# Segment-row broadcasts of both graph layers: larger spreads, two buffers per layer in place of four shared ones, and a new home for the second layer's buffers

A Trainium2 kernel in raw Bass, reviewed for correctness before it was run.

## The reference

~~~python
import numpy as np
import jax
import jax.numpy as jnp
def _softmax(x, axis=-1):
    return jax.nn.softmax(x, axis=axis)
def _gelu(x):
    return jax.nn.gelu(x, approximate=True)
def _silu(x):
    return jax.nn.silu(x)
def _sigmoid(x):
    return jax.nn.sigmoid(x)
def _layernorm(x, axis=-1, eps=1e-05):
    m = jnp.mean(x, axis=axis, keepdims=True)
    v = jnp.var(x, axis=axis, keepdims=True)
    return (x - m) / jnp.sqrt(v + eps)
def _scatter_add(tgt, idx, src, axis=0):
    return tgt.at[idx].add(src)
def _segment_sum(src, seg, n):
    return jax.ops.segment_sum(src, seg, n)
kernel_name = 'mk_gnn_preln_d2_gnn_r64_c96231'
def setup_inputs(seed: int=0):
    np.random.seed(seed)
    _w = jnp.asarray
    def _rec_inputs():
        import jax
        import jax.numpy as jnp
        _gk = jax.random.key(seed)
        x = -0.0003713 + 1 * jax.random.normal(jax.random.fold_in(_gk, 1), (3125, 64), jnp.float32)
        _s = jax.random.randint(jax.random.fold_in(_gk, 2), (25000,), 0, 3125, jnp.int32)
        _d = jax.random.randint(jax.random.fold_in(_gk, 3), (25000,), 0, 3125, jnp.int32)
        _loop = jnp.arange(3125, dtype=jnp.int32)
        src = jnp.concatenate([_s, _d, _loop])
        dst = jnp.concatenate([_d, _s, _loop])
        _o = jnp.argsort(dst, stable=True)
        src = src[_o]
        dst = dst[_o]
        edge_attr_8 = 0.000196303 + 1.00016 * jax.random.normal(jax.random.fold_in(_gk, 11), (53125, 8), jnp.float32)
        return (x, src, dst, edge_attr_8)
    x, src, dst, edge_attr_8 = _rec_inputs()
    def _L0_gnn_setup():
        import jax, jax.numpy as jnp
        import numpy as np
        E = 3125
        M = 50000
        IN_DIM = 64
        EMBED = 64
        H = 8
        D = EMBED // H
        def _segment_softmax(logits, index, num_segments):
            seg_max = jax.ops.segment_max(logits, index, num_segments=num_segments)
            seg_max = jnp.where(jnp.isfinite(seg_max), seg_max, 0.0)
            ex = jnp.exp(logits - seg_max[index])
            seg_sum = jax.ops.segment_sum(ex, index, num_segments=num_segments)
            return ex / (seg_sum[index] + 1e-16)
        key = jax.random.key(seed)
        ks = jax.random.split(key, 12)
        s = 1.0 / np.sqrt(IN_DIM)
        inp = {'edge_features': jax.random.normal(ks[0], (E, IN_DIM), dtype=jnp.float32), 'e2e': jax.random.randint(ks[1], (2, M), 0, E, dtype=jnp.int32), 'attn_bias': jax.random.normal(ks[2], (M, H), dtype=jnp.float32), 'Wq': jax.random.uniform(ks[3], (IN_DIM, EMBED), jnp.float32, -s, s), 'bq': jax.random.uniform(ks[4], (EMBED,), jnp.float32, -s, s), 'Wk': jax.random.uniform(ks[5], (IN_DIM, EMBED), jnp.float32, -s, s), 'bk': jax.random.uniform(ks[6], (EMBED,), jnp.float32, -s, s), 'Wv': jax.random.uniform(ks[7], (IN_DIM, EMBED), jnp.float32, -s, s), 'bv': jax.random.uniform(ks[8], (EMBED,), jnp.float32, -s, s), 'Wo': jax.random.uniform(ks[9], (EMBED, EMBED), jnp.float32, -s, s), 'bo': jax.random.uniform(ks[10], (EMBED,), jnp.float32, -s, s)}
        return inp
    _L0_gnn_all = _L0_gnn_setup()
    _L0_gnn_in = {k: v for k, v in _L0_gnn_all.items() if k in ('Wq', 'bq', 'Wk', 'bk', 'Wv', 'bv', 'Wo', 'bo')}
    del _L0_gnn_all
    def _L1_gnn_setup():
        import jax, jax.numpy as jnp
        import numpy as np
        N_NODES = 25000
        N_EDGES = 6250
        D_IN = 64
        D_MODEL = 128
        D_OUT = 64
        N_HEADS = 4
        N_LAYERS = 2
        def _layer_norm(x, scale, bias, eps=1e-06):
            mu = jnp.mean(x, axis=-1, keepdims=True)
            var = jnp.var(x, axis=-1, keepdims=True)
            return (x - mu) * jax.lax.rsqrt(var + eps) * scale + bias
        def _gt_layer(embeds, edge_index, qT, kT, vT, ln_scale, ln_bias):
            rows, cols = (edge_index[0], edge_index[1])
            nvar = embeds.shape[0]
            hd = D_MODEL // N_HEADS
            row_e = embeds[rows]
            col_e = embeds[cols]
            q = (row_e @ qT).reshape(-1, N_HEADS, hd)
            k = (col_e @ kT).reshape(-1, N_HEADS, hd)
            v = (col_e @ vT).reshape(-1, N_HEADS, hd)
            att = jnp.clip(jnp.einsum('ehd,ehd->eh', q, k), -10.0, 10.0)
            exp_att = jnp.exp(att)
            att_norm = jax.ops.segment_sum(exp_att, rows, num_segments=nvar)[rows]
            att = exp_att / (att_norm + 1e-08)
            res = (att[..., None] * v).reshape(-1, D_MODEL)
            agg = jax.ops.segment_sum(res, rows, num_segments=nvar)
            out = agg + embeds
            return _layer_norm(out, ln_scale, ln_bias)
        key = jax.random.key(seed)
        ks = jax.random.split(key, 12)
        glorot = jax.nn.initializers.glorot_uniform()
        inp = {'graph_node': jax.random.normal(ks[0], (N_NODES, D_IN), dtype=jnp.float32), 'edge_index': jax.random.randint(ks[1], (2, N_EDGES), 0, N_NODES, dtype=jnp.int64) if jax.config.jax_enable_x64 else jax.random.randint(ks[1], (2, N_EDGES), 0, N_NODES, dtype=jnp.int32), 'W_P_w': glorot(ks[2], (D_IN, D_MODEL), jnp.float32), 'W_P_b': jnp.zeros((D_MODEL,), jnp.float32), 'W_pos': jax.random.uniform(ks[3], (1, D_MODEL), jnp.float32, -0.02, 0.02), 'qT': glorot(ks[4], (N_LAYERS, D_MODEL, D_MODEL), jnp.float32), 'kT': glorot(ks[5], (N_LAYERS, D_MODEL, D_MODEL), jnp.float32), 'vT': glorot(ks[6], (N_LAYERS, D_MODEL, D_MODEL), jnp.float32), 'ln_scale': jnp.ones((N_LAYERS, D_MODEL), jnp.float32), 'ln_bias': jnp.zeros((N_LAYERS, D_MODEL), jnp.float32), 'inv_w': glorot(ks[7], (D_MODEL, D_OUT), jnp.float32), 'inv_b': jnp.zeros((D_OUT,), jnp.float32)}
        return inp
    _L1_gnn_all = _L1_gnn_setup()
    _L1_gnn_in = {k: v for k, v in _L1_gnn_all.items() if k in ('W_P_w', 'W_P_b', 'W_pos', 'qT', 'kT', 'vT', 'ln_scale', 'ln_bias', 'inv_w', 'inv_b')}
    del _L1_gnn_all
    return {'x': x, 'src': src, 'dst': dst, 'edge_attr_8': edge_attr_8, 'L0_gnn_Wq': _L0_gnn_in['Wq'], 'L0_gnn_bq': _L0_gnn_in['bq'], 'L0_gnn_Wk': _L0_gnn_in['Wk'], 'L0_gnn_bk': _L0_gnn_in['bk'], 'L0_gnn_Wv': _L0_gnn_in['Wv'], 'L0_gnn_bv': _L0_gnn_in['bv'], 'L0_gnn_Wo': _L0_gnn_in['Wo'], 'L0_gnn_bo': _L0_gnn_in['bo'], 'L1_gnn_W_P_w': _L1_gnn_in['W_P_w'], 'L1_gnn_W_P_b': _L1_gnn_in['W_P_b'], 'L1_gnn_W_pos': _L1_gnn_in['W_pos'], 'L1_gnn_qT': _L1_gnn_in['qT'], 'L1_gnn_kT': _L1_gnn_in['kT'], 'L1_gnn_vT': _L1_gnn_in['vT'], 'L1_gnn_ln_scale': _L1_gnn_in['ln_scale'], 'L1_gnn_ln_bias': _L1_gnn_in['ln_bias'], 'L1_gnn_inv_w': _L1_gnn_in['inv_w'], 'L1_gnn_inv_b': _L1_gnn_in['inv_b']}
def reference(x, src, dst, edge_attr_8, L0_gnn_Wq, L0_gnn_bq, L0_gnn_Wk, L0_gnn_bk, L0_gnn_Wv, L0_gnn_bv, L0_gnn_Wo, L0_gnn_bo, L1_gnn_W_P_w, L1_gnn_W_P_b, L1_gnn_W_pos, L1_gnn_qT, L1_gnn_kT, L1_gnn_vT, L1_gnn_ln_scale, L1_gnn_ln_bias, L1_gnn_inv_w, L1_gnn_inv_b):
    import jax
    import jax.numpy as jnp
    def _L0_gnn_ref(edge_features, e2e, attn_bias, Wq, bq, Wk, bk, Wv, bv, Wo, bo):
        import jax, jax.numpy as jnp
        import numpy as np
        E = 3125
        M = 50000
        IN_DIM = 64
        EMBED = 64
        H = 8
        D = EMBED // H
        def _segment_softmax(logits, index, num_segments):
            seg_max = jax.ops.segment_max(logits, index, num_segments=num_segments)
            seg_max = jnp.where(jnp.isfinite(seg_max), seg_max, 0.0)
            ex = jnp.exp(logits - seg_max[index])
            seg_sum = jax.ops.segment_sum(ex, index, num_segments=num_segments)
            return ex / (seg_sum[index] + 1e-16)
        src_e, dst_e = (e2e[0], e2e[1])
        scale = D ** (-0.5)
        q = (edge_features @ Wq + bq).reshape(E, H, D)
        k = (edge_features @ Wk + bk).reshape(E, H, D)
        v = (edge_features @ Wv + bv).reshape(E, H, D)
        q_dst = q[dst_e]
        k_src = k[src_e]
        logits = jnp.sum(q_dst * k_src, axis=-1) * scale
        logits = logits + attn_bias
        attn = _segment_softmax(logits, dst_e, E)
        msg = v[src_e] * attn[..., None]
        out = jax.ops.segment_sum(msg, dst_e, num_segments=E)
        out = out.reshape(E, EMBED)
        return out @ Wo + bo
    def _L1_gnn_ref(graph_node, edge_index, W_P_w, W_P_b, W_pos, qT, kT, vT, ln_scale, ln_bias, inv_w, inv_b):
        import jax, jax.numpy as jnp
        import numpy as np
        N_NODES = 25000
        N_EDGES = 6250
        D_IN = 64
        D_MODEL = 128
        D_OUT = 64
        N_HEADS = 4
        N_LAYERS = 2
        def _layer_norm(x, scale, bias, eps=1e-06):
            mu = jnp.mean(x, axis=-1, keepdims=True)
            var = jnp.var(x, axis=-1, keepdims=True)
            return (x - mu) * jax.lax.rsqrt(var + eps) * scale + bias
        def _gt_layer(embeds, edge_index, qT, kT, vT, ln_scale, ln_bias):
            rows, cols = (edge_index[0], edge_index[1])
            nvar = embeds.shape[0]
            hd = D_MODEL // N_HEADS
            row_e = embeds[rows]
            col_e = embeds[cols]
            q = (row_e @ qT).reshape(-1, N_HEADS, hd)
            k = (col_e @ kT).reshape(-1, N_HEADS, hd)
            v = (col_e @ vT).reshape(-1, N_HEADS, hd)
            att = jnp.clip(jnp.einsum('ehd,ehd->eh', q, k), -10.0, 10.0)
            exp_att = jnp.exp(att)
            att_norm = jax.ops.segment_sum(exp_att, rows, num_segments=nvar)[rows]
            att = exp_att / (att_norm + 1e-08)
            res = (att[..., None] * v).reshape(-1, D_MODEL)
            agg = jax.ops.segment_sum(res, rows, num_segments=nvar)
            out = agg + embeds
            return _layer_norm(out, ln_scale, ln_bias)
        embeds = graph_node @ W_P_w + W_P_b + W_pos
        for l in range(N_LAYERS):
            embeds = _gt_layer(embeds, edge_index, qT[l], kT[l], vT[l], ln_scale[l], ln_bias[l])
        return embeds @ inv_w + inv_b
    edge_index = jnp.stack([src, dst])
    h = jnp.maximum(_layernorm(x, axis=-1), 0.0)
    x = x + _L0_gnn_ref(h, edge_index, edge_attr_8, L0_gnn_Wq, L0_gnn_bq, L0_gnn_Wk, L0_gnn_bk, L0_gnn_Wv, L0_gnn_bv, L0_gnn_Wo, L0_gnn_bo)
    h = jnp.maximum(_layernorm(x, axis=-1), 0.0)
    x = x + _L1_gnn_ref(h, edge_index, L1_gnn_W_P_w, L1_gnn_W_P_b, L1_gnn_W_pos, L1_gnn_qT, L1_gnn_kT, L1_gnn_vT, L1_gnn_ln_scale, L1_gnn_ln_bias, L1_gnn_inv_w, L1_gnn_inv_b)
    return x
_drawn_inputs = setup_inputs
def setup_inputs(seed=0):
    import zlib
    import numpy as np
    out = dict(_drawn_inputs(seed))
    spreads = {'L1_gnn_W_P_b': (0.0, 0.1),
     'L1_gnn_ln_scale': (1.0, 0.2),
     'L1_gnn_ln_bias': (0.0, 0.1),
     'L1_gnn_inv_b': (0.0, 0.1)}
    factors = {'L0_gnn_Wq': 6.327,
     'L0_gnn_bq': 8.0,
     'L0_gnn_Wk': 5.882,
     'L0_gnn_bk': 8.0,
     'L1_gnn_W_pos': 3.035}
    for name, (base, spread) in spreads.items():
        noise = np.random.default_rng([zlib.crc32(name.encode()), seed]).standard_normal(out[name].shape)
        drawn = base * np.exp(spread * noise) if base else spread * noise
        out[name] = jnp.asarray(drawn.astype(out[name].dtype))
    for name, factor in factors.items():
        out[name] = (out[name] * factor).astype(out[name].dtype)
    return out
~~~

## The kernel before

This version passed the check below.

Parts that the change does not touch are left out, as marked.

~~~python
import itertools
from contextlib import ExitStack
import concourse.bass as bass
from concourse import mybir
P = 128
N = 3125
E = 53125
D0, H0 = 64, 8
DM, H1 = 128, 4
LAYERS = 2
NB = -(-N // P)
NPAD = NB * P
TG = 4
SLOTS = 4
RING = 10
HI = 32
W0P = 2 + H0
VW0 = 96
PB = 512 // VW0
NP = -(-NB // PB)
BIG = 1.0e38
CB = 4
EC = -(-E // P)
TAIL = E - (EC - 1) * P
EG = 4
NEG = EC // EG
QUAD = 4
SIZES = [1, 1, 2, 2, 3] + [QUAD] * 23 + [2, 1]
ENDS = list(itertools.accumulate(SIZES))
NQ = len(SIZES)
T = 440
NG = T // TG
BC = 8
FAR = -1000
WHOLE = 1.5 * 2 ** 23
CLAMPED = "the vector engine clamps the block numbers to the last block"
PC = EC // 4
STEPS = 3
CG = EC // EG
INV = 2
FREE = 68
HEAD = 8
AHEAD = 4
LATE = 72
LOW = 2048
C = -(-NB // CB)
OWN = [(c, range(c * CB, min(c * CB + CB, NB))) for c in range(C)]
FIRST = [OWN[C - 1]] + OWN[:C - 1]
assert (2 + AHEAD) * EG * P // 2 <= (NP - 1) * T
assert NB % CB == 1 and N % P and ENDS[-1] == NEG and NPAD - N < P
assert T * P + P > E + NB * (P - 1) and T % BC == 0 and BC % TG == 0
assert EC % 4 == 0 and PC % EG == 0 and T * (LOW - 1) < 1 << 24 and NPAD * P < LOW * LOW and T <= 512
def turned_groups(g):
    per, first = 4 * (2 * NB + 1) // STEPS // 4, 4 * NG // 4
    at = lambda n: min(CG, max(0, (n - per) * CG // (first - per - 3)))
    return range(at(g), at(g + 1))
assert turned_groups(NG - 4).stop == CG and 4 <= INV * EG // 2
assert all(m // (PC // EG) < (g + 1) * STEPS // (2 * NB + 1) for g in range(NG) for m in turned_groups(g))
def build(nc, x, src, dst, edge_attr, wq, bq, wk, bk, wv, bv, wo, bo, wp, wpb, wpos, qT, kT, vT,
          ln_scale, ln_bias, inv_w, inv_b, out):
    f32, i32, f16, bf16 = mybir.dt.float32, mybir.dt.int32, mybir.dt.float16, mybir.dt.bfloat16
    ALU = mybir.AluOpType
    ACT = mybir.ActivationFunctionType
    AX = mybir.AxisListType
    ds = bass.ds
    ctx = ExitStack()
    with ctx:
        def sb(name, shape, dt=f32):
            return ctx.enter_context(nc.sbuf_tensor(name, shape, dt))
        def dram(name, shape, dt=f32):
            return nc.dram_tensor(name, shape, dt, kind="Internal").ap()
        def sem(name):
            return ctx.enter_context(nc.semaphore(name))
        def sems(name, n):
            return [sem(f"{name}{k}") for k in range(n)]
        sorted_d = dram("sorted_d", [P * T, W0P])
        segT0_d = dram("segT0_d", [T, P], bf16)
        segT1_d = dram("segT1_d", [T, P], bf16)
        kv0_d = dram("kv0_d", [NPAD, 2 * D0])
        kv1_d = [dram(f"kv1_{l}_d", [NPAD, 2 * DM]) for l in range(LAYERS)]
# ... lines 81 to 88 left out
        ones16 = sb("ones16", [P, P], f16)
        node = sb("node", [P, 1])
        S0 = sb("S0", [P, T, W0P])
        rows0 = sb("rows0", [P, EC], i32)
        gate0 = sb("gate0", [P, T + 1])
# ... lines 94 to 104 left out
        arena = sb("arena", [P, T * D0 + 256])
        work = sb("work", [P, 5632])
        def taker(tensor, taken):
            at = [taken]
            def take(*shape, dt=f32):
                size = 1
                for n in shape:
                    size *= n
                words = size if dt in (f32, i32) else -(-size // 2)
                ap = tensor[:, at[0]:at[0] + words]
                at[0] += words
                if dt is not f32:
                    ap = ap.bitcast(dt)[:, 0:size]
                if len(shape) == 2:
                    ap = ap.rearrange("p (a b) -> p a b", a=shape[0])
                if len(shape) == 3:
                    ap = ap.rearrange("p (a b c) -> p a b c", a=shape[0], b=shape[1])
                return ap
            return take
        take = taker(arena, 18944)
        src1, dst1 = take(EC, dt=i32), take(EC, dt=i32)
        digit_i = take(EC, dt=i32)
        khi, klo = take(EC, dt=f16), take(EC, dt=f16)
        keyc = take(EC)
        A16 = take(2, EG, HI, dt=f16)
        B16 = take(2, EG, P, dt=f16)
        AT = take(2, EG, P)[0:HI]
        diag = take(2 * EG, P, dt=f16)
        zeros16 = take(P, dt=f16)
        Hs = take(2, P + 3)[0:HI]
        more = take(2 * QUAD * EG * 3).rearrange("p (q c k) -> p q c k", q=2, k=3)
# ... lines 136 to 139 left out
        look = take(4)[0:HI]
        tiles_i = take(2, dt=i32)[0:HI, 0:1]
        tiles_f, ends0 = (take(1)[0:HI] for _ in range(2))
        ge0_all = take(T)
# ... lines 144 to 148 left out
        near16, low16 = near_low[:, 0:2, :, :], near_low[:, 2:2 + AHEAD, :, :]
        high16 = take(AHEAD, EG, HI, dt=f16)
        attr = work[:, P:P + EC * H0].rearrange("p (a b) -> p a b", a=EC)
        kvst = attr.rearrange("p a b -> p (a b)")[:, 0:NB * 2 * D0].rearrange("p (a b) -> p a b", a=NB)
        take = taker(arena, 0)
        hs_early, sq_early = take(NB, D0), take(NB, D0)
        take = taker(arena, FREE * TG * D0)
        blk_f = take(EC, dt=f16)
        tot1, cnt1, end1, base1, ge1 = take(NB), take(NB), take(NB), take(NB), take(T)[0:NB]
        cnt1_i = take(NB, dt=i32)
        sel1, endp1 = take(NB)[0:NB], take(2)[0:NB, 0:1]
        word_i = take(EC, dt=i32)
        A1 = take(NB, EC, dt=f16)
        M1 = take(NB, PC)
        place1 = take(EC, dt=i32)
        place_f = take(EC)
        ones1 = take(PC)
        digit1 = take(PC, dt=i32)
        values = arena[:, 0:T * D0].rearrange("p (t c) -> p t c", c=D0)
        segT = arena[:, T * D0:T * D0 + 256].bitcast(bf16).rearrange("p (a e) -> p a e", a=4)[0:T // 4]
        take = taker(arena, 0)
        emb = take(NB, DM)
        res = take(NB, DM)
        embT = take(2, CB * P)
        stats = take(2, CB, 6)
        moments = take(NB, 2)
        qkv = take(NB, 3 * DM)
        hs, sq = take(NB, D0), take(NB, D0)
        more_kv = [take(TG, 2 * DM) for _ in range(RING - SLOTS)]
        diff = work[:, 0:P]
        take = taker(work, 0)
        RT = take(2, TG * P)
        segb = take(4, BC * P, dt=bf16)
        prod = take(2, TG, DM)
        vw = take(3, TG, DM)
        take = taker(work, 2 * TG * P)
        bwd = take(H0 + 1, T + 2)
        take = taker(work, 2 * TG * P + 4 * BC * P // 2 + 2 * TG * DM)
        vw0 = take(2, TG, VW0)
        take = taker(work, 2 * TG * P + 4 * BC * P // 2 + 2 * TG * DM)
        lanes = take(2 * INV, EG, P, dt=f16)
        xs = sb("xs", [P, NB, D0])
        mean = sb("mean", [P, NB])
        var = sb("var", [P, NB])
        W0 = sb("W0", [D0 + 1, 3 * D0])
        Wo = sb("Wo", [D0 + 1, D0])
        Wp = sb("Wp", [D0 + 2, DM])
        W1 = sb("W1", [P, LAYERS, 3, DM])
        lns = sb("lns", [P, LAYERS])
        lnb = sb("lnb", [P, LAYERS])
        lns_bc = sb("lns_bc", [P, DM])
        lnb_bc = sb("lnb_bc", [P, DM])
        invw = sb("invw", [P, D0])
        invb = sb("invb", [P, D0])
        eps = sb("eps", [P, 1])
        kv = sb("kv", [P, SLOTS, TG, 2 * DM])
        ring = [kv[:, n, :, :] for n in range(SLOTS)] + more_kv
        kv_flat = kv[:, :, :, :].rearrange("p a b c -> p (a b c)")
        hT = kv_flat[0:D0 + 2, 0:NPAD]
        near = SLOTS * TG * 2 * D0
        kv_near = kv_flat[:, 0:near].rearrange("p (a b c) -> p a b c", a=SLOTS, b=TG)
        take = taker(kv_flat, near)
        stairs = take(INV, EG, T, dt=f16)
        take = taker(kv_flat, near)
        turned = [take(T) for _ in range(4)]
        fwd = kv_flat[:, 0:(H0 + 1) * (T + 2)].rearrange("p (h t) -> p h t", h=H0 + 1)
        R = sb("R", [P, SLOTS, TG, P])
        chunks = R[:, :, :, :].rearrange("p a b c -> p (a b c)")
        q0 = chunks[:, 0:NB * D0].rearrange("p (a b) -> p a b", a=NB)
        iota_t = chunks[:, NB * D0:NB * D0 + T]
        take = taker(chunks, 0)
        chunk_f, chunk_b = take(H0 + 1, NB), take(H0 + 1, NB)
        meets, whole = take(NB), take(NB)
        meets_h, whole_h = take(H0, NB), take(H0, NB)
        CH = NB * H0 // 2
        carry = take(2, 2, P)[0:CH]
        link = take(2, P)[0:CH]
        lines = work[0:CH, 0:8 * P].rearrange("p (k a e) -> p k a e", k=4, a=2)
        red = sb("red", [P, 2, TG * H0])
        wts = sb("wts", [P, 3, TG, H1])
        rden = sb("rden", [P, NB, H0])
        PS = ctx.enter_context(nc.psum_tensor("PS", [P, 8 * 512], f32))
# ... lines 231 to 292 left out
        s_gate = sem("s_gate")
        s_RT0 = sem("s_RT0")
        s_qe0 = sem("s_qe0")
        s_prod0 = sem("s_prod0")
# ... lines 297 to 327 left out
        s_tab1 = sem("s_tab1")
        s_clear = sem("s_clear")
        s_dist1 = sem("s_dist1")
        s_R1 = sem("s_R1")
        s_RT1 = sem("s_RT1")
        s_qe1 = sem("s_qe1")
        s_prod1 = sem("s_prod1")
        s_red1 = sem("s_red1")
        s_clip1 = sem("s_clip1")
        s_exp1 = sem("s_exp1")
        s_vw1 = sem("s_vw1")
        s_sum1 = sem("s_sum1")
        s_num = sem("s_num")
        s_var1 = sem("s_var1")
        s_std1 = sem("s_std1")
        s_y = sem("s_y")
        s_yT = sem("s_yT")
        s_fin = sem("s_fin")
        s_add = sem("s_add")
        s_kv0 = sems("s_kv0_", SLOTS)
        s_kv1 = sems("s_kv1_", RING)
        s_segb0 = sems("s_segb0_", 4)
        s_segb1 = sems("s_segb1_", 4)
        vcount = [0]
        def vstep(ins):
            vcount[0] += 1
            ins.then_inc(s_v, 1)
            nc.vector.wait_ge(s_v, vcount[0])
        def vlag(ins):
            vcount[0] += 1
            ins.then_inc(s_v, 1)
            nc.vector.wait_ge(s_v, vcount[0] - 1)
        def since(eng, semaphore, value):
            if value > 0:
                eng.wait_ge(semaphore, value)
        H = banks[0][0:HI, 0:P]
        KEYS = [banks[2 + n][:, 0:2 * P] for n in range(2)]
        LOOK = [banks[4 + n][:, 0:2 * (P + 3)].rearrange("p (j e) -> p j e", j=2) for n in range(2)]
        ATP = banks[6].bitcast(f16)[0:HI, 0:EG * P].rearrange("p (j e) -> p j e", j=EG)
        STARTS = banks[7][0:HI, 0:1]
        BLOCKS0 = banks[7][:, 0:T]
        SPAN = banks[7][0:1, 480:480 + HI]
        COUNTS, BEFORE = banks[7][:, 0:NB], banks[7][:, 32:32 + NB]
        BLOCKS1 = banks[7][:, 0:T]
        def loads_sync(sp):
            most = (EC - 1) * P
            sp.wait_ge(s_tail, 1)
            for to, at in ((src1, src), (dst1, dst)):
                sp.dma_start(to[:, 0:EC - 1], at[0:most].rearrange("(p t) -> p t", p=P)).then_inc(s_ends, 16)
                sp.dma_start(to[0:TAIL, EC - 1:EC], at[most:E].rearrange("(p t) -> p t", t=1)
                             ).then_inc(s_ends, 16)
            load_x(sp)
# ... lines 380 to 383 left out
            sp.wait_ge(s_pat, 1)
            sp.dma_start(sorted_d.rearrange("(p t) w -> p t w", p=P), S0[:, :, :]).then_inc(s_fill, 16)
        def sorted_sync(sp):
            sp.wait_ge(s_sc0, 16 * EC)
            sp.wait_ge(s_tab0, 16 * C)
            rows = sorted_d.rearrange("(p t) w -> p t w", p=P)
            sp.dma_start(S0[:, 0:HEAD * TG, :], rows[:, 0:HEAD * TG, :]).then_inc(s_head, 16)
            sp.dma_start(S0[:, HEAD * TG:T, :], rows[:, HEAD * TG:T, :]).then_inc(s_S, 16)
        iota_h = iota16[:, 0:HI].unsqueeze(1).to_broadcast([P, EG, HI])
        iota_l = iota16[:, :].unsqueeze(1).to_broadcast([P, EG, P])
        def highs(to, g):
            cols = slice(g * EG, g * EG + EG)
            return nc.vector.tensor_tensor(to, iota_h, khi[:, cols].unsqueeze(2).to_broadcast([P, EG, HI]),
                                           ALU.is_equal)
        def lows(to, g):
            cols = slice(g * EG, g * EG + EG)
            return nc.vector.tensor_tensor(to, iota_l, klo[:, cols].unsqueeze(2).to_broadcast([P, EG, P]),
                                           ALU.is_equal)
        def onehots(g, b):
            highs(A16[:, b, :, :], g)
# ... lines 404 to 412 left out
        def payload_gpsimd(gp):
            gp.wait_ge(s_ends, 64)
            gp.wait_ge(s_attr, 32)
            gp.wait_ge(s_fill, 16)
            nc.gpsimd.tensor_scalar(S0[:, 0:EC, 0:1], dst1.unsqueeze(2), 1.0, None, ALU.add)
            nc.gpsimd.tensor_copy(S0[:, 0:EC, 1:2].bitcast(i32), src1.unsqueeze(2)).then_inc(s_pay, 1)
            nc.gpsimd.tensor_copy(S0[:, 0:EC - 1, 2:W0P], attr[:, 0:EC - 1, :])
            nc.gpsimd.tensor_copy(S0[0:TAIL, EC - 1, 2:W0P], attr[0:TAIL, EC - 1, :]).then_inc(s_paya, 1)
        def sort_vector(dve):
            for g in range(NEG):
# ... lines 423 to 477 left out
        def rows_vector(dve, q):
# ... lines 479 to 487 left out
            vstep(nc.vector.scalar_tensor_tensor(ln, ln, -WHOLE, rest, ALU.add, ALU.mult))
            nc.vector.tensor_tensor(rows0[:, last - n:last], ln, at, ALU.add).then_inc(s_row, 1)
            dve.wait_ge(s_row, q + 1)
        def tables0_vector(dve):
# ... lines 492 to 594 left out
        def scatter0_gpsimd(gp, q):
            gp.wait_ge(s_row, q + 1)
            for c in range((ENDS[q] - SIZES[q]) * EG, ENDS[q] * EG):
                n = P if c < EC - 1 else TAIL
                gp.indirect_dma_start(
                    out=sorted_d, out_offset=bass.IndirectOffsetOnAxis(ap=rows0[0:n, c:c + 1], axis=0),
                    in_=S0[0:n, c, :], in_offset=None).then_inc(s_sc0, 16)
        def scatters_gpsimd(gp):
            gp.wait_ge(s_fill, 16)
# ... lines 604 to 677 left out
        STAIRS = [banks[2 + n][:, 0:T] for n in range(2)]
# ... lines 679 to 722 left out
        def constants_gpsimd(gp):
# ... lines 724 to 733 left out
            gstep(nc.gpsimd.memset(S0[:, :, :], 0.0))
            nc.gpsimd.memset(S0[:, :, 0:1], float(FAR)).then_inc(s_pat, 1)
        def constants_vector(dve):
            nc.vector.memset(ones, 1.0)
# ... lines 738 to 824 left out
        def gather0_gpsimd(gp):
            gp.wait_ge(s_tab0, 16 * C)
            gp.wait_ge(s_head, 16)
            for g in range(NG):
# ... lines 829 to 832 left out
                for j in range(TG):
                    t = g * TG + j
                    gp.indirect_dma_start(
                        out=kv_near[:, g % SLOTS, j, :], out_offset=None, in_=kv0_d,
                        in_offset=bass.IndirectOffsetOnAxis(ap=S0[:, t, 1:2].bitcast(i32), axis=0)
                    ).then_inc(s_kv0[g % SLOTS], 16)
        def seg0_vector(dve):
            dve.wait_ge(s_head, 16)
            dve.wait_ge(s_S, 16)
            nodes = S0[:, :, 0:1].rearrange("p t w -> p (t w)")
            nc.vector.tensor_tensor(seg0[:, :], nodes, blk_bc, ALU.subtract).then_inc(s_seg0, 1)
            dve.wait_ge(s_seg0, 1)
            vstep(nc.vector.tensor_tensor(gate0[:, 1:T], nodes[:, 1:T], nodes[:, 0:T - 1], ALU.is_equal))
            nc.vector.memset(gate0[:, 0:1], -BIG)
            nc.vector.memset(gate0[:, T:T + 1], -BIG)
            nc.vector.tensor_scalar(gate0[:, 1:T], gate0[:, 1:T], 2 * BIG, -BIG, ALU.mult, ALU.add).then_inc(s_gate, 1)
            dve.wait_ge(s_t0, 1)
            nc.vector.tensor_copy(segT, banks[7][0:T // 4, :].rearrange("p (a e) -> p a e", a=4)).then_inc(s_t0s, 1)
        def seg_tensor(pe, seg, ready, turned):
            pe.wait_ge(ready, 1)
            n = T // 4
            for a in range(4):
                done = nc.tensor.transpose(banks[7][0:n, a * P:(a + 1) * P], seg[:, a * n:(a + 1) * n],
                                           ident[:, :])
            done.then_inc(turned, 1)
        def seg0_sync(sp):
            sp.wait_ge(s_t0s, 1)
            sp.dma_start(segT0_d.rearrange("(a p) e -> p a e", a=4), segT).then_inc(s_t0d, 16)
            sp.wait_ge(s_t0d, 16)
        def spread0_sync(sp):
            for u in range(T // BC):
                since(sp, s_RT0, (u - 3) * (BC // TG))
                sp.dma_start(segb[:, u % 4, :], segT0_d[u * BC:(u + 1) * BC, :].rearrange("t e -> (t e)")
                             .partition_broadcast(P)).then_inc(s_segb0[u % 4], 16)
        def a_vector(dve):
            def one_hot_t(g):
                u = g // (BC // TG)
                dve.wait_ge(s_segb0[u % 4], 16 * (u // 4 + 1))
                since(dve, s_qe0, g - 1)
                at = (g % (BC // TG)) * TG * P
                nc.vector.tensor_scalar(RT[:, g % 2, :], segb[:, u % 4, at:at + TG * P], node[:, 0:1], None,
                                        ALU.is_equal).then_inc(s_RT0, 1)
            one_hot_t(0)
            dve.wait_ge(s_span, 1)
            load_spans()
            for g in range(NG):
                if g + 1 < NG:
                    one_hot_t(g + 1)
                dve.wait_ge(s_kv0[g % SLOTS], 16 * TG * (g // SLOTS + 1))
                dve.wait_ge(s_qe0, g + 1)
                since(dve, s_red0, g - 1)
                nc.vector.tensor_tensor(prod[:, g % 2, :, 0:D0], kv_near[:, g % SLOTS, :, 0:D0],
                                        banks[g % 2][:, 0:TG * D0].rearrange("p (j c) -> p j c", j=TG),
                                        ALU.mult).then_inc(s_prod0, 1)
                dve.wait_ge(s_prod0, g + 1)
                since(dve, s_lg0, g - 1)
                nc.vector.tensor_reduce(red[:, g % 2, :].rearrange("p (j h) -> p j h", j=TG),
                                        prod[:, g % 2, :, 0:D0].rearrange("p j (h d) -> p j h d", h=H0),
                                        AX.X, ALU.add).then_inc(s_red0, 1)
                dve.wait_ge(s_red0, g + 1)
                at = S0[:, g * TG:(g + 1) * TG, 2:W0P]
                nc.vector.scalar_tensor_tensor(
                    at, red[:, g % 2, :].rearrange("p (j h) -> p j h", j=TG), (D0 // H0) ** -0.5, at,
                    ALU.mult, ALU.add).then_inc(s_lg0, 1)
                for n in range(g * STEPS, min((g + 1) * STEPS, 4 * (2 * NB + 1))):
                    group_step(dve, n // (2 * NB + 1), n % (2 * NB + 1))
                for m in turned_groups(g):
# ... lines 900 to 902 left out
        def load_tensor(table, g, most):
            _, got = nc.values_load_multi_w_load_instructions(
                table[:, g * TG:(g + 1) * TG], min_val=0, max_val=most, engines=[mybir.EngineType.PE],
                skip_runtime_bounds_check_because=CLAMPED)
            return got
        def a_tensor(pe):
            table = q0[:, :, :].rearrange("p b c -> p (b c)")
            for g in range(NG):
                blocks = load_tensor(blk0, g, NB - 1)
                pe.wait_ge(s_RT0, g + 1)
                since(pe, s_prod0, g - 1)
                for j in range(TG):
                    done = nc.tensor.matmul(banks[g % 2][:, j * D0:(j + 1) * D0], RT[:, g % 2, j * P:(j + 1) * P],
                                            table[:, ds(blocks[j] * D0, D0)], start=True, stop=True)
                done.then_inc(s_qe0, 1)
# ... lines 918 to 927 left out
        LGT = S0[:, :, 2:W0P].rearrange("p t h -> p h t")
# ... lines 929 to 933 left out
        def runs(source_f, source_b):
            for h in range(H0):
                nc.vector.tensor_tensor_scan(fwd[:, h, 1:T + 1], gate0[:, 0:T], source_f[:, h, :], -BIG, ALU.min,
                                             ALU.max)
                done = nc.vector.tensor_tensor_scan(bwd[:, h, T:0:-1], gate0[:, T:0:-1], source_b[:, h, ::-1], -BIG,
                                                    ALU.min, ALU.max)
            vstep(done)
        def max_vector(dve):
# ... lines 942 to 944 left out
            for n in range(2):
                nc.vector.memset(banks[n], 0.0)
            nodes = S0[:, :, 0:1].rearrange("p t w -> p w t")
            for line in (fwd, bwd):
                nc.vector.tensor_copy(line[:, H0:H0 + 1, 1:T + 1], nodes)
# ... lines 950 to 981 left out
            nc.vector.tensor_tensor(carry[:, 1, :, 0:P - 1], joined[:, :, 1:P], first_b[:, :, 1:P],
                                    ALU.min).then_inc(s_carry, 1)
            dve.wait_ge(s_carries, 1)
            into = banks[5][:, 0:2 * NB * H0].rearrange("p (k h b) -> p k h b", k=2, h=H0)
# ... lines 986 to 1015 left out
        def max_scalar(act):
# ... lines 1017 to 1022 left out
            at = S0[:, :, 2:W0P]
            nc.scalar.activation(at, at, ACT.Exp).then_inc(s_ex, 1)
            act.wait_ge(s_ex, 1)
        def b_vector(dve):
            dve.wait_ge(s_ex, 1)
            vstep(nc.vector.memset(vw0[:, :, :, D0 + H0:VW0], 0.0))
            for g in range(NG):
                since(dve, s_sum0, g - SLOTS + 1)
                for j in range(TG):
                    t = g * TG + j
                    done = nc.vector.tensor_scalar(R[:, g % SLOTS, j, :], iota[:, :], seg0[:, t:t + 1], None,
                                                   ALU.is_equal)
                done.then_inc(s_R0, 1)
                since(dve, s_sum0, g - 1)
                nc.vector.tensor_tensor(
                    vw0[:, g % 2, :, 0:D0].rearrange("p j (h d) -> p j h d", h=H0),
                    values[:, g * TG:(g + 1) * TG, :].rearrange("p j (h d) -> p j h d", h=H0),
                    S0[:, g * TG:(g + 1) * TG, 2:W0P].unsqueeze(3).to_broadcast([P, TG, H0, D0 // H0]),
                    ALU.mult).then_inc(s_vw0, 1)
        def b_scalar(act):
            for g in range(NG):
                since(act, s_sum0, g - 1)
                nc.scalar.copy(vw0[:, g % 2, :, D0:D0 + H0], S0[:, g * TG:(g + 1) * TG, 2:W0P]).then_inc(s_wb, 1)
        def b_tensor(pe):
            pe.wait_ge(s_clear0, 1)
# ... lines 1048 to 1056 left out
        PARTS = [(banks[n][:, 0:(min(n * PB + PB, NB) - n * PB) * VW0].rearrange("p (b c) -> p b c", c=VW0),
                  n * PB, min(n * PB + PB, NB)) for n in range(NP)]
        def out0_vector(dve):
            dve.wait_ge(s_sum0, NG)
            for sums, lo, hi in PARTS:
                done = nc.vector.tensor_scalar(rden[:, lo:hi, :], sums[:, :, D0:D0 + H0], 1e-16, None, ALU.add)
            vstep(done)
            flat = rden[:, :, :].rearrange("p b h -> p (b h)")
            vstep(nc.vector.reciprocal(flat, flat))
            for sums, lo, hi in PARTS:
                done = nc.vector.tensor_tensor(
                    hs[:, lo:hi, :].rearrange("p b (h d) -> p b h d", h=H0),
                    sums[:, :, 0:D0].rearrange("p b (h d) -> p b h d", h=H0),
                    rden[:, lo:hi, :].unsqueeze(3).to_broadcast([P, hi - lo, H0, D0 // H0]), ALU.mult)
            done.then_inc(s_hn, 1)
            for g in range(4):
                lo, hi = g * 7, min(g * 7 + 7, NB)
                dve.wait_ge(s_o, g + 1)
                vstep(nc.vector.tensor_tensor(
                    xs[:, lo:hi, :], xs[:, lo:hi, :],
                    banks[g][:, 0:(hi - lo) * D0].rearrange("p (b c) -> p b c", c=D0), ALU.add))
        def ones_gpsimd(gp):
            gp.wait_ge(s_shift, 1)
            nc.gpsimd.memset(hT[D0:D0 + 2, :], 1.0).then_inc(s_rows, 1)
        def out_tensor(pe):
            pe.wait_ge(s_rows, 1)
            for g in range(4):
                for b in range(g * 7, min(g * 7 + 7, NB)):
                    done = nc.tensor.matmul(banks[g][:, (b % 7) * D0:(b % 7 + 1) * D0],
                                            hT[0:D0 + 1, b * P:(b + 1) * P], Wo[:, :], start=True, stop=True)
                done.then_inc(s_o, 1)
        def seg1_vector(dve):
            dve.wait_ge(s_S1, 1)
            nc.vector.tensor_copy(seg1, S1[:, :, 0:1].rearrange("p t w -> p (t w)")).then_inc(s_seg1, 1)
            dve.wait_ge(s_t1, 1)
            nc.vector.tensor_copy(segT, banks[7][0:T // 4, :].rearrange("p (a e) -> p a e", a=4)).then_inc(s_t1s, 1)
        def seg1_sync(sp):
            sp.wait_ge(s_t1s, 1)
            sp.dma_start(segT1_d.rearrange("(a p) e -> p a e", a=4), segT).then_inc(s_t1d, 16)
            sp.wait_ge(s_t1d, 16)
        def spread1_sync(sp, l, parts):
            for u in parts:
                n = u + l * (T // BC)
                if n >= 4:
                    sp.wait_ge(s_RT1, (n - 3) * (BC // TG))
                sp.dma_start(segb[:, n % 4, :], segT1_d[u * BC:(u + 1) * BC, :].rearrange("t e -> (t e)")
                             .partition_broadcast(P)).then_inc(s_segb1[n % 4], 16)
        def tables1_sync(sp, l):
            ready = l * NB
            for c, own in (FIRST if l else OWN):
                ready += len(own)
                sp.wait_ge(s_qkv, ready)
                sp.dma_start(kv1_d[l][own[0] * P:(own[-1] + 1) * P].rearrange("(b p) c -> p b c", p=P),
                             qkv[:, own[0]:own[-1] + 1, DM:3 * DM]).then_inc(s_tab1, 16)
        def embed_tensor(pe):
            for c, own in OWN:
                w = len(own) * P
                lo = c * CB * P
                since(pe, s_eTs, c - 1)
                nc.tensor.matmul(banks[c % 2][:, 0:w], Wp[:, :], hT[:, lo:lo + w], start=True,
                                 stop=True).then_inc(s_eT, 1)
                since(pe, s_en, c - 1)
                for b in own:
                    done = nc.tensor.matmul(banks[2 + c % 2][:, (b % CB) * DM:(b % CB + 1) * DM],
                                            hT[:, b * P:(b + 1) * P], Wp[:, :], start=True, stop=True)
                done.then_inc(s_emb, 1)
                project1_tensor(pe, 0, c, own)
        def project1_tensor(pe, l, c, own):
# ... lines 1125 to 1151 left out
        NUM = PS[:, 0:NB * DM].rearrange("p (b c) -> p b c", c=DM)
        rden1 = rden[:, :, :].rearrange("p b h -> p (b h)")[:, 0:NB * H1]
        rden1_h = rden1.rearrange("p (b h) -> p b h", h=H1)
        DEN = PS[:, NB * DM:NB * (DM + H1)]
        def clear_vector(dve, l):
            dve.wait_ge(s_qkv, (l + 1) * NB)
            for n in range(7):
                done = nc.vector.memset(banks[n], 0.0)
            done.then_inc(s_clear, 1)
        def gather1_gpsimd(gp, l):
            if l == 0:
                gp.wait_ge(s_S1, 1)
            gp.wait_ge(s_tab1, 16 * C * (l + 1))
            for g in range(NG):
                n = l * NG + g
                s = n % RING
                since(gp, s_vw1, n - RING + 1)
                for j in range(TG):
                    t = g * TG + j
                    gp.indirect_dma_start(
                        out=ring[s][:, j, :], out_offset=None, in_=kv1_d[l],
                        in_offset=bass.IndirectOffsetOnAxis(ap=S1[:, t, 1:2], axis=0)).then_inc(s_kv1[s], 16)
        def c_vector(dve, l):
            def one_hot_t(g):
                n = l * NG + g
                if g % (BC // TG) == 0:
                    u = n // (BC // TG)
                    dve.wait_ge(s_segb1[u % 4], 16 * (u // 4 + 1))
                since(dve, s_qe1, n - 1)
                at = (g % (BC // TG)) * TG * P
                nc.vector.tensor_scalar(RT[:, g % 2, :], segb[:, (n // (BC // TG)) % 4, at:at + TG * P],
                                        node[:, 0:1], None, ALU.is_equal).then_inc(s_RT1, 1)
            def logits(g):
                n = l * NG + g
                s = n % RING
                dve.wait_ge(s_kv1[s], 16 * TG * (n // RING + 1))
                dve.wait_ge(s_qe1, n + 1)
                nc.vector.tensor_tensor(prod[:, g % 2, :, :], ring[s][:, :, 0:DM],
                                        banks[7].rearrange("p (j c) -> p j c", j=TG),
                                        ALU.mult).then_inc(s_prod1, 1)
                dve.wait_ge(s_prod1, n + 1)
                since(dve, s_exp1, n - 1)
                nc.vector.tensor_reduce(red[:, g % 2, 0:TG * H1].rearrange("p (j h) -> p j h", j=TG),
                                        prod[:, g % 2, :, :].rearrange("p j (h d) -> p j h d", h=H1),
                                        AX.X, ALU.add).then_inc(s_red1, 1)
                dve.wait_ge(s_red1, n + 1)
                nc.vector.tensor_scalar(red[:, g % 2, 0:TG * H1], red[:, g % 2, 0:TG * H1], -10.0, 10.0,
                                        ALU.max, ALU.min).then_inc(s_clip1, 1)
            def weigh(g):
                n = l * NG + g
                s = n % RING
                dve.wait_ge(s_exp1, n + 1)
                since(dve, s_sum1, n - 2)
# ... lines 1205 to 1243 left out
        def c_tensor(pe, l):
# ... lines 1245 to 1249 left out
            def expand(g):
                n = l * NG + g
                pe.wait_ge(s_RT1, n + 1)
                since(pe, s_prod1, n)
                table = qkv.rearrange("p b c -> p (b c)")
                for j in range(TG):
                    done = nc.tensor.matmul(banks[7][:, j * DM:(j + 1) * DM], RT[:, g % 2, j * P:(j + 1) * P],
                                            table[:, ds(blocks[g % 3][j] * (3 * DM), DM)], start=True, stop=True)
                done.then_inc(s_qe1, 1)
# ... lines 1259 to 1278 left out
        def post_vector(dve, l):
# ... lines 1280 to 1316 left out
            if not last:
                for c, own in OWN:
                    lo, hi = own[0], own[-1] + 1
                    to = [P, hi - lo, DM]
                    dve.wait_ge(s_y, C)
                    vstep(nc.vector.tensor_tensor(emb[:, lo:hi, :], res[:, lo:hi, :],
                                                  lns_bc[:, :].unsqueeze(1).to_broadcast(to), ALU.mult))
                    vstep(nc.vector.tensor_tensor(emb[:, lo:hi, :], emb[:, lo:hi, :],
                                                  lnb_bc[:, :].unsqueeze(1).to_broadcast(to), ALU.add))
        def post_scalar(act, l):
            def std(i, c, own):
                lo, hi = own[0], own[-1] + 1
                act.wait_ge(s_var1, l * C + i + 1)
                nc.scalar.activation(var[:, lo:hi], moments[:, lo:hi, 1], ACT.Sqrt,
                                     bias=eps[:, 0:1]).then_inc(s_std1, 1)
            def features(i, c, own):
# ... lines 1333 to 1373 left out
                    since(pe, s_add, i - 1)
                    for b in own:
                        done = nc.tensor.matmul(banks[6 + i % 2][:, (b % CB) * D0:(b % CB + 1) * D0],
                                                embT[:, i % 2, (b % CB) * P:(b % CB + 1) * P], invw[:, :],
                                                start=True, stop=True)
                    done.then_inc(s_fin, 1)
            for i in range(C + 1):
                if i < C:
                    turn(i, *FIRST[i])
                if i > 0:
                    project(i - 1, *FIRST[i - 1])
        block = ctx.enter_context(nc.Block())
        @block.sync
        def _(sp):
            loads_sync(sp)
            tables0_sync(sp)
            sorted_sync(sp)
            seg0_sync(sp)
            spread0_sync(sp)
            tables1_sync(sp, 0)
            seg1_sync(sp)
            spread1_sync(sp, 0, range(T // BC))
            spread1_sync(sp, 1, range(4))
            tables1_sync(sp, 1)
            spread1_sync(sp, 1, range(4, T // BC))
            for i, (c, own) in enumerate(FIRST):
                sp.wait_ge(s_add, i + 1)
                lo, hi = own[0] * P, min((own[-1] + 1) * P, N)
                if hi % P:
                    sp.dma_start(out[lo:hi], xs[0:hi - lo, own[0], :]).then_inc(s_out, 16)
                else:
                    sp.dma_start(out[lo:hi].rearrange("(b p) c -> p b c", p=P),
                                 xs[:, own[0]:own[-1] + 1, :]).then_inc(s_out, 16)
            sp.wait_ge(s_out, 16 * C)
        @block.gpsimd
        def _(gp):
            constants_gpsimd(gp)
            payload_gpsimd(gp)
            scatters_gpsimd(gp)
            gather0_gpsimd(gp)
            ones_gpsimd(gp)
            for l in range(LAYERS):
                gather1_gpsimd(gp, l)
        @block.vector
        def _(dve):
            constants_vector(dve)
# ... lines 1420 to 1479 left out
_INS = ['x', 'src', 'dst', 'edge_attr_8', 'L0_gnn_Wq', 'L0_gnn_bq', 'L0_gnn_Wk', 'L0_gnn_bk', 'L0_gnn_Wv',
# ... lines 1481 to 1483 left out
def kernel(**inputs):
# ... lines 1485 to 1490 left out
    for name in _INS:
        a = _np.ascontiguousarray(inputs[name])
        arrays[f"in_{name}_dram"] = a
        args.append(nc.dram_tensor(f"in_{name}_dram", a.shape, _mybir.dt.from_np(a.dtype), kind="ExternalInput").ap())
    args.append(nc.dram_tensor("out_0_dram", (N, D0), _mybir.dt.from_np(_np.dtype("float32")),
# ... lines 1496 to 1500 left out
~~~

## The change

The kernel broadcasts transposed segment numbers to all 128 partitions so that the vector engine can build one-hot matrices by comparing them with the partition number. The change makes these broadcasts fewer and larger: 16 columns per DMA in the first layer and 32 in the second, each with two alternating buffers instead of four. The first layer's pair keeps its old space in `work`. The second layer's pair is laid over `S0`, the sorted edge table that only the first layer uses, and the last, shorter spread is clipped to `T`.

~~~diff
--- before.py
+++ after.py
@@ -29,9 +29,10 @@
 ENDS = list(itertools.accumulate(SIZES))
 NQ = len(SIZES)
 T = 440
 NG = T // TG
-BC = 8
+BC0, BC1 = 16, 32
+SPREADS0, SPREADS1 = -(-T // BC0), -(-T // BC1)
 FAR = -1000
 WHOLE = 1.5 * 2 ** 23
 CLAMPED = "the vector engine clamps the block numbers to the last block"
 PC = EC // 4
@@ -47,9 +48,10 @@
 OWN = [(c, range(c * CB, min(c * CB + CB, NB))) for c in range(C)]
 FIRST = [OWN[C - 1]] + OWN[:C - 1]
 assert (2 + AHEAD) * EG * P // 2 <= (NP - 1) * T
 assert NB % CB == 1 and N % P and ENDS[-1] == NEG and NPAD - N < P
-assert T * P + P > E + NB * (P - 1) and T % BC == 0 and BC % TG == 0
+assert T * P + P > E + NB * (P - 1) and T % TG == 0 and BC0 % TG == 0 and BC1 % TG == 0
+assert 2 * BC1 * P // 2 <= T * W0P
 assert EC % 4 == 0 and PC % EG == 0 and T * (LOW - 1) < 1 << 24 and NPAD * P < LOW * LOW and T <= 512
 def turned_groups(g):
     per, first = 4 * (2 * NB + 1) // STEPS // 4, 4 * NG // 4
     at = lambda n: min(CG, max(0, (n - per) * CG // (first - per - 3)))
@@ -177,17 +179,19 @@
         more_kv = [take(TG, 2 * DM) for _ in range(RING - SLOTS)]
         diff = work[:, 0:P]
         take = taker(work, 0)
         RT = take(2, TG * P)
-        segb = take(4, BC * P, dt=bf16)
+        segb0 = take(2, BC0 * P, dt=bf16)
         prod = take(2, TG, DM)
         vw = take(3, TG, DM)
         take = taker(work, 2 * TG * P)
         bwd = take(H0 + 1, T + 2)
-        take = taker(work, 2 * TG * P + 4 * BC * P // 2 + 2 * TG * DM)
+        take = taker(work, 2 * TG * P + BC0 * P + 2 * TG * DM)
         vw0 = take(2, TG, VW0)
-        take = taker(work, 2 * TG * P + 4 * BC * P // 2 + 2 * TG * DM)
+        take = taker(work, 2 * TG * P + BC0 * P + 2 * TG * DM)
         lanes = take(2 * INV, EG, P, dt=f16)
+        segb1 = S0[:, :, :].rearrange("p t w -> p (t w)")[:, 0:BC1 * P].bitcast(bf16).rearrange(
+            "p (n e) -> p n e", n=2)
         xs = sb("xs", [P, NB, D0])
         mean = sb("mean", [P, NB])
         var = sb("var", [P, NB])
         W0 = sb("W0", [D0 + 1, 3 * D0])
@@ -345,10 +349,10 @@
         s_fin = sem("s_fin")
         s_add = sem("s_add")
         s_kv0 = sems("s_kv0_", SLOTS)
         s_kv1 = sems("s_kv1_", RING)
-        s_segb0 = sems("s_segb0_", 4)
-        s_segb1 = sems("s_segb1_", 4)
+        s_segb0 = sems("s_segb0_", 2)
+        s_segb1 = sems("s_segb1_", 2)
         vcount = [0]
         def vstep(ins):
             vcount[0] += 1
             ins.then_inc(s_v, 1)
@@ -859,19 +863,21 @@
             sp.wait_ge(s_t0s, 1)
             sp.dma_start(segT0_d.rearrange("(a p) e -> p a e", a=4), segT).then_inc(s_t0d, 16)
             sp.wait_ge(s_t0d, 16)
         def spread0_sync(sp):
-            for u in range(T // BC):
-                since(sp, s_RT0, (u - 3) * (BC // TG))
-                sp.dma_start(segb[:, u % 4, :], segT0_d[u * BC:(u + 1) * BC, :].rearrange("t e -> (t e)")
-                             .partition_broadcast(P)).then_inc(s_segb0[u % 4], 16)
+            for u in range(SPREADS0):
+                lo, hi = u * BC0, min((u + 1) * BC0, T)
+                since(sp, s_RT0, (u - 1) * (BC0 // TG))
+                sp.dma_start(segb0[:, u % 2, 0:(hi - lo) * P], segT0_d[lo:hi, :].rearrange("t e -> (t e)")
+                             .partition_broadcast(P)).then_inc(s_segb0[u % 2], 16)
         def a_vector(dve):
             def one_hot_t(g):
-                u = g // (BC // TG)
-                dve.wait_ge(s_segb0[u % 4], 16 * (u // 4 + 1))
+                u = g // (BC0 // TG)
+                if g % (BC0 // TG) == 0:
+                    dve.wait_ge(s_segb0[u % 2], 16 * (u // 2 + 1))
                 since(dve, s_qe0, g - 1)
-                at = (g % (BC // TG)) * TG * P
-                nc.vector.tensor_scalar(RT[:, g % 2, :], segb[:, u % 4, at:at + TG * P], node[:, 0:1], None,
+                at = (g % (BC0 // TG)) * TG * P
+                nc.vector.tensor_scalar(RT[:, g % 2, :], segb0[:, u % 2, at:at + TG * P], node[:, 0:1], None,
                                         ALU.is_equal).then_inc(s_RT0, 1)
             one_hot_t(0)
             dve.wait_ge(s_span, 1)
             load_spans()
@@ -1094,14 +1100,17 @@
             sp.wait_ge(s_t1s, 1)
             sp.dma_start(segT1_d.rearrange("(a p) e -> p a e", a=4), segT).then_inc(s_t1d, 16)
             sp.wait_ge(s_t1d, 16)
         def spread1_sync(sp, l, parts):
+            def compared(n):
+                return n // SPREADS1 * NG + min((n % SPREADS1 + 1) * (BC1 // TG), NG)
             for u in parts:
-                n = u + l * (T // BC)
-                if n >= 4:
-                    sp.wait_ge(s_RT1, (n - 3) * (BC // TG))
-                sp.dma_start(segb[:, n % 4, :], segT1_d[u * BC:(u + 1) * BC, :].rearrange("t e -> (t e)")
-                             .partition_broadcast(P)).then_inc(s_segb1[n % 4], 16)
+                n = u + l * SPREADS1
+                lo, hi = u * BC1, min((u + 1) * BC1, T)
+                if n >= 2:
+                    sp.wait_ge(s_RT1, compared(n - 2))
+                sp.dma_start(segb1[:, n % 2, 0:(hi - lo) * P], segT1_d[lo:hi, :].rearrange("t e -> (t e)")
+                             .partition_broadcast(P)).then_inc(s_segb1[n % 2], 16)
         def tables1_sync(sp, l):
             ready = l * NB
             for c, own in (FIRST if l else OWN):
                 ready += len(own)
@@ -1173,15 +1182,15 @@
                         in_offset=bass.IndirectOffsetOnAxis(ap=S1[:, t, 1:2], axis=0)).then_inc(s_kv1[s], 16)
         def c_vector(dve, l):
             def one_hot_t(g):
                 n = l * NG + g
-                if g % (BC // TG) == 0:
-                    u = n // (BC // TG)
-                    dve.wait_ge(s_segb1[u % 4], 16 * (u // 4 + 1))
+                u = l * SPREADS1 + g // (BC1 // TG)
+                if g % (BC1 // TG) == 0:
+                    dve.wait_ge(s_segb1[u % 2], 16 * (u // 2 + 1))
                 since(dve, s_qe1, n - 1)
-                at = (g % (BC // TG)) * TG * P
-                nc.vector.tensor_scalar(RT[:, g % 2, :], segb[:, (n // (BC // TG)) % 4, at:at + TG * P],
-                                        node[:, 0:1], None, ALU.is_equal).then_inc(s_RT1, 1)
+                at = (g % (BC1 // TG)) * TG * P
+                nc.vector.tensor_scalar(RT[:, g % 2, :], segb1[:, u % 2, at:at + TG * P], node[:, 0:1], None,
+                                        ALU.is_equal).then_inc(s_RT1, 1)
             def logits(g):
                 n = l * NG + g
                 s = n % RING
                 dve.wait_ge(s_kv1[s], 16 * TG * (n // RING + 1))
@@ -1391,12 +1400,12 @@
             seg0_sync(sp)
             spread0_sync(sp)
             tables1_sync(sp, 0)
             seg1_sync(sp)
-            spread1_sync(sp, 0, range(T // BC))
-            spread1_sync(sp, 1, range(4))
+            spread1_sync(sp, 0, range(SPREADS1))
+            spread1_sync(sp, 1, range(2))
             tables1_sync(sp, 1)
-            spread1_sync(sp, 1, range(4, T // BC))
+            spread1_sync(sp, 1, range(2, SPREADS1))
             for i, (c, own) in enumerate(FIRST):
                 sp.wait_ge(s_add, i + 1)
                 lo, hi = own[0] * P, min((own[-1] + 1) * P, N)
                 if hi % P:
~~~

## The check

The check is the build for the chip, then a run in the instruction-level simulator with its race detector on. The run must end, and the outputs must be finite and agree with the reference within bounds. The ways it can end:

A. it passes
B. a data race: two accesses to the same memory (SBUF, PSUM or DRAM) that nothing orders, a PSUM bank conflict among them
C. a semaphore race: a wait that different increments can meet, or an increment or clear that is not ordered with a wait and can change what the wait sees
D. deadlock or hang: instructions wait on each other for ever, whether the build finds the cycle, the simulator stops, or the run times out
E. NaN or inf turns up in an output or on the way
F. wrong values: finite, but they differ from the reference by more than the check allows
G. a read of memory that was never written or still holds another tile's data, or an access out of bounds
H. the build refuses the kernel: no space, an operand or instruction that the hardware rules do not allow, or a check of the builder such as low-precision accumulation
I. the chip stops the program with an error

## The review, before the run

Constants: T=440, TG=4, NG=110, P=128, W0P=10. `SPREADS0` is 28 with a last spread of 8 columns. `SPREADS1` is 14 with a last spread of 24 columns.

**Layout of `work`.** The old `segb` held 4·8·128 bf16, which is 2048 words. `segb0 = take(2, BC0 * P, dt=bf16)` holds 4096 bf16, also 2048 words. `BC0 * P` in the two later `taker` calls is 2048 as well, so `prod`, `vw`, `vw0` and `lanes` do not move. `vw` still ends at word 5632, the size of `work`.

**`segb0` reuse.** Spread u overwrites the buffer of spread u-2, whose last group is 4(u-1)-1. `since(sp, s_RT0, (u - 1) * (BC0 // TG))` waits for exactly 4(u-1) comparisons. Spreads 0 and 1 go without a wait and cover the same bytes that the four unwaited spreads covered before.

**`s_segb0` counts.** Each semaphore gets 14 DMAs, or 224. The last wait, u=27 at group 108, is 16·(13+1)=224. Waiting only when `g % (BC0 // TG) == 0` is enough, because the groups run in order on one engine. Two DMAs never share one semaphore in flight: spread u+2 needs comparisons that follow the wait for spread u. This is the one-semaphore-per-slot rule of the Trainium skill's "DMA: Bandwidth & Descriptors".

**Clipped tails.** Layer 0, groups 108 and 109 read elements 0 to 1023, and 8·128=1024 were written. Layer 1, groups 104 to 109 read up to 5·512+512=3072, and 24·128=3072 were written. No stale columns are read.

**`segb1` reuse across layers.** `compared(n)` gives 8, 16, …, 104, 110 in the first pass and 118, … in the second. Spread 14 reuses spread 12's buffer and waits for 104. Spread 15 reuses spread 13's and waits for 110. The `min(..., NG)` prevents an unreachable or misaligned 112. `SPREADS1` is even, so parity and `16 * (u // 2 + 1)` carry on correctly with `u = l * SPREADS1 + g // (BC1 // TG)`.

**Deadlock.** Spread n needs only comparisons fed by spreads up to n-2. Before `tables1_sync(sp, 1)` the sync engine waits for at most 110 comparisons, all of which belong to the first pass. The first wait after it, for n=16, is 118 and is fed by spread 14, already issued. No cycle appears.

**`segb1` over `S0`.** The view takes 4096 of 4400 words, which the new assert covers. The flatten, slice and bitcast have the same form as `taker(kv_flat, near)`. Source and destination are both bf16, so the sync queue does no cast.

The visible last readers of `S0` are the multiply in `b_vector` and the copy in `b_scalar`. Both feed `vw0` and so the sums counted by `s_sum0`. `out0_vector` waits for `s_sum0` at NG, and the features, the embedding and `s_qkv` follow from it. `tables1_sync(sp, 0)` waits for all NB of those before the first `spread1_sync`. The index reads in `gather0_gpsimd` are closed earlier by `s_kv0`. The path through `b_tensor` is partly out of view, but its sums need both halves of `vw0`.

**Least trusted place.** The definitions of `S1` and `seg1` are not shown. If either were a view of `S0`, the spreads would overwrite indices or segment numbers that the second layer still reads. `S1` is an i32 table of two words per column, and its `turned` temporaries share `kv` with `fwd`. This suggests that it is made before the max phase, while `S0` is live, so a separate tensor is likely. `seg1` is used as a ready access pattern and could be a view, but `gate0` or `seg0` would serve. A hidden leftover use of `BC` or `segb` would stop the build; every visible use was replaced.

**Numerics.** The same values are compared, with the same dtypes.

Chances: A 87%, B 4%, C 1%, D 2%, E 1%, F 2%, G 1%, H 2%, I 0%.

Forecast: A

## The result

The version passed the check. It also gave the right result on a Trainium2 chip.

## Why

The check passed and the chip gave the right result. Neither tells which line was decisive, so what follows is read from the code.

**First layer, buffer reuse.** Spread u overwrites what spread u-2 left in `segb0`. The last reader of that buffer is group 4(u-1)-1. `since(sp, s_RT0, (u - 1) * (BC0 // TG))` waits for 4(u-1) comparisons, exactly that group's increment. Keeping the old depth, `u - 3`, would have let spread u land while spread u-2 was still being compared, a race (not run).

**The move of the wait.** The vector engine now waits for a spread only at its first group, under `if g % (BC0 // TG) == 0`. The later groups of the spread follow in order on the same engine. Each semaphore takes 14 DMAs of 16, so 224, and the last wait, u = 27, asks for 16·(27//2+1) = 224.

**Second layer, numbering of spreads.** NG is 110 and a spread covers 8 groups, so 14 spreads cover 112 places for 110 groups. The old form divided the running group number: `u = n // (BC // TG)`. That worked because 110 is a multiple of 2. With 8 it would give 110 // 8 = 13 for the first group of the second pass. That group would read the buffer of spread 13, whose wait of 16·7 = 112 was long met, instead of spread 14 (not run). `u = l * SPREADS1 + g // (BC1 // TG)` restarts the division in each pass and gives 14.

**Second layer, buffer reuse.** `compared(n)` counts comparisons with the same restart. It gives 104 for spread 12, 110 for spread 13 and 118 for spread 14. A plain `(n - 1) * (BC1 // TG)` would ask for 112 before spread 15, two more than the first pass makes. Whether the second pass could supply the two while the sync engine still stands there depends on parts left out.

**Short last spreads.** `hi` is clipped to T. The last first-layer spread writes 8·128 = 1024 elements and groups 108 and 109 read up to 1024. The last second-layer spread writes 24·128 = 3072 and groups 104 to 109 read up to 3072. Nothing stale is read. Without the clip on `hi`, the source slices would ask for rows past the 440 of `segT0_d` and `segT1_d` (not run).

**`segb1` in `S0`.** The view needs 4096 words of 4400, which `assert 2 * BC1 * P // 2 <= T * W0P` holds. The visible late readers of `S0`, the multiply in `b_vector` and the copy in `b_scalar`, feed `vw0`. `out0_vector` waits for `s_sum0` at NG. `tables1_sync(sp, 0)`, which precedes every second-layer spread on the sync engine, waits for `s_qkv` up to NB. Issuing the first spreads earlier, before that call, would lose this ordering and leave at most the wait on `s_t1s` in `seg1_sync` (not run).

**Space in `work`.** Two buffers of 16 columns take the same 2048 words as four of 8, and both later takers use `BC0 * P`, also 2048. `prod`, `vw`, `vw0` and `lanes` stay where they were.

**Not settled.** Where `S1` and `seg1` live, and who increments `s_qkv` and `s_sum0`, stands in parts left out. The pass makes it very unlikely that anything still needed shares the bytes of `segb1`. Whether the larger spreads are faster is not shown.

## On a chip

This version also gave the right result on a Trainium2 chip, but one right run does not show every timing. One thing to check beyond a simulator pass is DMA completion: the Trainium skill's "DMA: Bandwidth & Descriptors" says that two DMAs in flight on one semaphore can meet a wait early. Here the code gives each buffer its own semaphore and issues the next DMA for it only after the comparisons that used the last.

## The review in hindsight

The forecast was right. The step that decided it was counting both passes with real numbers: "gives 8, 16, …, 104, 110 in the first pass and 118, … in the second", together with the running spread number that loads and comparisons share. Its parity would alternate for an odd `SPREADS1` too, so the evenness that the review names is not needed. The clipped tails were also closed by lines rather than by trust, and the `S0` ordering was followed by lines as far as they are printed.

One phrase names two alternatives, and the printed code shows one of them. The review says that `min(..., NG)` "prevents an unreachable or misaligned 112". Misaligned is shown: the first pass makes only 110 comparisons. Unreachable is not: spread 14 is already issued when spread 15 waits, and the two missing comparisons belong to the second pass, whose order on the vector engine is partly left out.

The review checked the new spread index but did not say why the old form, `u = n // (BC // TG)`, had to go. The reason is that 110 is a multiple of 2 and not of 8.

## What to carry to other kernels

When a block size changes, look for counts that ran on across passes because the pass length was a multiple of the old size; if it is not one of the new size, the division must restart per pass, on top of the number of blocks in the passes before. Check that the buffer, the wait value and the reuse wait all follow that running number: a semaphore that is not cleared keeps its count, so a wait value that started again from zero would be met early. When the number of buffers falls from four to two, recompute the reuse distance from the last reader and check the clipped tail on both the writing and the reading side. When a buffer moves into a tensor of an earlier phase, list that tensor's last readers and writers and find the wait on the issuing engine that comes after them all.
